# A change to a kernel

A Trainium2 kernel in raw Bass. Each change is traced through the code before it is run; then its result is given, and at the end why.

## The inputs

From the reference program:

~~~python
kernel_name = 'mk_perceiver_d1_seqx_r8_c9bd00'
~~~

The reference program's inputs, by name, type and shape:

~~~text
x: float32 [16, 32, 512]
ctx_4096: float32 [16, 512, 512]
L0_xattn_Wq: float32 [512, 512]
L0_xattn_Wk: float32 [512, 128]
L0_xattn_Wv: float32 [512, 128]
L0_xattn_Wo: float32 [512, 512]
L0_attn_Wq: float32 [512, 512]
L0_attn_Wk: float32 [512, 128]
L0_attn_Wv: float32 [512, 128]
L0_attn_Wo: float32 [512, 512]
L0_ffn_weight_q3: int8 [8192, 12]
L0_ffn_weight_norm: float32 [8192, 1]
L0_ffn_bias: float32 [512]
~~~

## The kernel

This version passes the check below. Parts that the changes do not touch are left out, as marked.

~~~python
from contextlib import ExitStack
import numpy as np
import concourse.bass as bass
from concourse import mybir
from concourse.alu_op_type import AluOpType as ALU
F32 = mybir.dt.float32
F32R = mybir.dt.float32r
BF16 = mybir.dt.bfloat16
I32 = mybir.dt.int32
U8 = mybir.dt.uint8
ACT = mybir.ActivationFunctionType
AX = mybir.AxisListType.X
P = 128
B, S, D, KEYS = 16, 32, 512, 512
HEADS, G, HD = 32, 8, 16
R = HEADS // G
KV = G * HD
C = D // P
KT = KEYS // P
TOK = B * S
TILES = TOK // P
BPT = P // S
GS = 32
SCALE = float(HD) ** -0.5
EPS = 1e-5
MASKED = -1e30
NGRP = D * TILES // GS
NTRIP = NGRP * GS // 8
CHUNKED = ("residual1", "queries", "keys_values")
STEPS = [(step, c) for step in ("residual1", "normalise1", "transpose1", "queries", "keys_values", "heads_to_columns",
# ... lines 31 to 33 left out
SPLIT_AT = {(14, 1): 0, (14, 2): 1, (14, 4): 2, (14, 5): 3, (14, 6): 4, (14, 7): 5}
EARLY = {(14, 3): [(0, 0)], (14, 5): [(1, 0)], (14, 7): [(2, 0)], (15, 0): [(3, 0), (4, 0)],
# ... lines 36 to 40 left out
LATE = [(0, 3), (1, 3), (2, 3), (3, 3), (6, 2), (7, 2), (8, 2), (4, 3), (9, 2), (10, 2), (5, 3), (11, 2), (12, 2),
# ... lines 42 to 45 left out
K_PART = (0, 0, 0, 1, 1, 2)
Q_PART = (0, 1, 2, 0, 1, 0)
SLOTS = len(K_PART)
STACK = SLOTS * HD
HALF = G // 2
MROWS = 3 * HALF
ROWS = STACK + MROWS
VW = HD + 1
TILE = 32
def constants():
# ... lines 56 to 59 left out
    rope = np.tile(rope, (P // S, 1, 1)).astype(np.float32)
# ... lines 61 to 71 left out
def perceiver(nc, x_d, ctx_d, xwq_d, xwk_d, xwv_d, xwo_d, swq_d, swk_d, swv_d, swo_d, q3_d, norm_d, bias_d,
# ... lines 73 to 75 left out
    with ExitStack() as ctx:
        def sb(name, shape, dt=F32):
            return ctx.enter_context(nc.sbuf_tensor(name, shape, dt))
        def sem(name):
            return ctx.enter_context(nc.semaphore(name))
        ident = sb("ident_sb", [P, P])
        ident_h = sb("ident_h", [P, P], BF16)
# ... lines 83 to 91 left out
        cx = sb("cx", [P, 2, KT, D])
        cT_h = sb("cT_h", [P, C, KEYS], F32R)
        cT_l = sb("cT_l", [P, C, KEYS], F32R)
        kparts = sb("kparts", [P, 2, 3, KEYS], BF16)
        kres = sb("kres", [P, KEYS])
        vT = sb("vT", [P, KEYS])
# ... lines 98 to 100 left out
        zeros = sb("zeros", [P, KEYS], BF16)
        negmax = sb("negmax", [P, 2, G])
        maxres = sb("maxres", [P, 2, HALF])
        mparts = sb("mparts", [P, 2, 3, HALF], BF16)
        rden = sb("rden", [P, 2, G])
        o_raw = sb("o_raw", [P, 2, P])
        o_sb = sb("o_sb", [P, 2, G, HD])
        oT = sb("oT", [P, TILES, R, P])
# ... lines 109 to 159 left out
        def bank(name):
            return ctx.enter_context(nc.psum_tensor(name, [P, 512], F32))
        b_t = bank("b_t")
        b_x = bank("b_x")
        b_k = bank("b_k")
        b_v = bank("b_v")
        b_s = bank("b_s")
        b_c = [bank(f"b_c{i}") for i in range(2)]
        b_d = bank("b_d")
        b_y = (b_t, b_s)
        bank_x, bank_y = (b_k, b_t, b_c[0], b_x), (b_v, b_s, b_c[1], b_d)
        names = """wkv_loaded consts_loaded ident_loaded x_loaded xwq_loaded sel_loaded packed_loaded
            wkv_high wkv_split identh_ready ones_ready ctx_transposed ctx_high ctx_low k_summed v_chunk k_high k_res
            k_mid k_low vT_ready v_transposed v_ready s_ready max_ready mpart_high mpart_res mpart_mid mpart_ready
            m_transposed mrows_ready st_ready exp_ready pv_ready oraw_ready oraw_transposed rden_ready o_ready o_transposed oT_ready
            ln1_step ln1_var ln1_std xh_ready xh_transposed xhT_ready q_summed q_high q_res q_mid q_low
            wq_ordered zeros_ready unpack_step unpacked w_scaled w_step w_ready w_transposed wT_high wT_ready swq_high swq_ready swkv_high swkv_ready pv_zero weights_loaded swkv_loaded swq_loaded tail_weights_loaded
            wo_summed x1_ready xn_transposed xnT_high xnT_ready
            sq_summed sq_turned q_rot_ready skv_summed sk_turned v2_ready k_rot_ready q_transposed q2T_ready spread_ready
            v_spread vbd_ready k_transposed k2T_ready kbd_ready ss_summed smax_ready ss_shifted p2_ready ssum_ready rsum_ready
# ... lines 180 to 182 left out
        (wkv_loaded, consts_loaded, ident_loaded, x_loaded, xwq_loaded, sel_loaded, packed_loaded,
         wkv_high, wkv_split, identh_ready, ones_ready, ctx_transposed, ctx_high, ctx_low, k_summed, v_chunk, k_high, k_res,
         k_mid, k_low, vT_ready, v_transposed, v_ready, s_ready, max_ready, mpart_high, mpart_res, mpart_mid, mpart_ready,
         m_transposed, mrows_ready, st_ready, exp_ready, pv_ready, oraw_ready, oraw_transposed, rden_ready, o_ready, o_transposed, oT_ready,
         ln1_step, ln1_var, ln1_std, xh_ready, xh_transposed, xhT_ready, q_summed, q_high, q_res, q_mid, q_low,
         wq_ordered, zeros_ready, unpack_step, unpacked, w_scaled, w_step, w_ready, w_transposed, wT_high, wT_ready, swq_high, swq_ready, swkv_high, swkv_ready, pv_zero, weights_loaded, swkv_loaded, swq_loaded, tail_weights_loaded,
         wo_summed, x1_ready, xn_transposed, xnT_high, xnT_ready,
         sq_summed, sq_turned, q_rot_ready, skv_summed, sk_turned, v2_ready, k_rot_ready, q_transposed, q2T_ready, spread_ready,
         v_spread, vbd_ready, k_transposed, k2T_ready, kbd_ready, ss_summed, smax_ready, ss_shifted, p2_ready, ssum_ready, rsum_ready,
# ... lines 192 to 195 left out
        ctx_loaded = [sem(f"ctx_loaded{i}") for i in range(2)]
        kstack_loaded = [sem(f"kstack_loaded{i}") for i in range(4)]
        qstack_loaded = [sem(f"qstack_loaded{i}") for i in range(4)]
        FIRST, LAST, TRIPS = -2, B + 1, 3
        def slots(eng, slot, start, after=None):
            for n in range(FIRST, start):
                slot(n, 0)
                if after is not None:
                    after(n)
            with eng.Fori(0, TRIPS) as trip:
                for n in range(start, start + 4):
                    slot(n, trip)
            for n in range(start + 4 * TRIPS, LAST + 1):
                slot(n, 0)
        def looped(trip):
            return not isinstance(trip, int)
        def live(m, trip):
            return looped(trip) or 0 <= m < B
        def wait(eng, semaphore, per, m, extra, trip):
            base = per * m + extra
            if looped(trip):
                assert base >= 0
                eng.wait_ge(semaphore, 4 * per * trip + base)
            elif base > 0:
                eng.wait_ge(semaphore, base)
        def wait_ring(eng, semaphores, m, trip, dmas=1):
            ring = len(semaphores)
            base = 16 * dmas * (m // ring + 1)
            if looped(trip):
                eng.wait_ge(semaphores[m % ring], 16 * dmas * (4 // ring) * trip + base)
            elif m >= 0:
                eng.wait_ge(semaphores[m % ring], base)
        def splits_keys(n, g, trip):
            if not looped(trip) and (n, g) in ((-1, 7), (0, 0)):
                return g == 7
            return g == 0 and live(n + 1, trip)
        def count(eng, semaphore, value):
            if value > 0:
                eng.wait_ge(semaphore, value)
# ... lines 235 to 242 left out
        def early(n, g, steps):
            for number, t in EARLY.get((n, g), ()):
                take(number, t, steps)
        def late(steps):
            for number, t in LATE:
                take(number, t, steps)
        block = ctx.enter_context(nc.Block())
        @block.sync
        def _(sp):
            def load_ctx(m, trip):
                sp.dma_start(cx[:, m % 2], ctx_d[4 * trip + m].rearrange("(p a) d -> p a d", a=KT)).then_inc(ctx_loaded[m % 2], 16)
            def stack_keys(m, part):
                for s in range(SLOTS):
                    if K_PART[s] == part:
                        sp.dma_start(kstack[HD * s:HD * s + HD, m % 4], kparts[:, m % 2, part]).then_inc(kstack_loaded[m % 4], 16)
# ... lines 258 to 274 left out
            def slot(n, trip):
                if not looped(trip):
                    load_weights(n)
                m = n + 1
                if looped(trip):
                    through, passed, transposed, split = (
                        sp.snap(step * trip + base) for step, base in
                        ((4 * G, max(1, G * (n - 2))), (4 * G, G * (n - 1)), (4 * C, C * m + C), (4, m + 1)))
                else:
                    through, passed, transposed, split = max(1, G * (n - 2)), G * (n - 1), C * m + C, m + 1
                if live(m, trip):
                    if looped(trip) or n >= 1:
                        sp.wait_ge(st_ready, through)
                    if not looped(trip) and m in (2, 3):
                        sp.wait_ge(unpacked, 1)
                    for part, done in enumerate((k_high, k_mid, k_low)):
                        sp.wait_ge(done, split)
                        stack_keys(m, part)
                        if part == 1 and live(n + 3, trip):
                            sp.wait_ge(ctx_transposed, transposed)
                            load_ctx(n + 3, trip)
                if live(n + 2, trip) and (looped(trip) or n >= 0):
                    if looped(trip) or n > 1:
                        sp.wait_ge(st_ready, passed)
                    stack_queries(n + 2, trip)
# ... lines 300 to 324 left out
        @block.gpsimd
        def _(pool):
            nc.gpsimd.memset(vaug[:, :, :, :, HD:VW], 1.0).then_inc(ones_ready, 1)
            nc.gpsimd.memset(zeros[:], 0.0).then_inc(zeros_ready, 1)
            pool.wait_ge(zeros_ready, 1)
            def key_parts(m, trip):
                wait(pool, k_res, 1, m, 1, trip)
                wait_ring(pool, kstack_loaded, m - 2, trip, SLOTS)
# ... lines 333 to 346 left out
            def slot(n, trip):
                if live(n - 1, trip):
                    max_parts(n - 1, 1, trip)
                if splits_keys(n, 0, trip):
                    key_parts(n + 1, trip)
                if live(n, trip):
                    max_parts(n, 0, trip)
                for g in range(G):
                    early(n, g, steps)
# ... lines 356 to 394 left out
        def _(act):
# ... lines 396 to 402 left out
            def key_high(m, trip):
                wait(act, k_summed, 1, m, 1, trip)
                wait_ring(act, kstack_loaded, m - 2, trip, SLOTS)
                nc.scalar.activation(kparts[:, m % 2, 0], b_k[:], ACT.Copy).then_inc(k_high, 1)
            def max_rows(m, half, trip):
                wait(act, m_transposed, 2, m, half + 1, trip)
                nc.scalar.activation(qstack[STACK:ROWS, m % 4, HALF * half:HALF * half + HALF],
                                     b_x[STACK:ROWS, 0:P // 2].bitcast(BF16).unsqueeze(1).to_broadcast([MROWS, HALF, P]),
                                     ACT.Copy).then_inc(mrows_ready, 1)
            def slot(n, trip):
                for g in range(G):
                    if splits_keys(n, g, trip):
                        key_high(n + 1 + g // 7, trip)
                    if g == 1 and live(n + 1, trip):
                        m = n + 1
                        wait(act, v_chunk, C, m, C, trip)
                        wait(act, v_transposed, 1, m, 0, trip)
                        nc.scalar.activation(vT[:], b_v[:], ACT.Copy).then_inc(vT_ready, 1)
                    if g % 2 == 0 and live(n + 2, trip):
                        m, c = n + 2, g // 2
                        wait(act, ctx_transposed, C, m, c + 1, trip)
                        wait(act, v_chunk, C, m - 1, c + 1, trip)
                        nc.scalar.activation(cT_h[:, c], b_t[:], ACT.Copy).then_inc(ctx_high, 1)
                        if not looped(trip):
                            head(n, g)
                    if g == 2 and live(n - 1, trip):
                        max_rows(n - 1, 1, trip)
                    if live(n - 1, trip):
                        m = n - 1
                        wait(act, st_ready, G, m, g + 1, trip)
                        wait(act, pv_ready, 2, m - 1, g // HALF + 1, trip)
                        nc.scalar.activation(pT[:, g], b_c[g % 2][:].rearrange("p (a n) -> p a n", a=KT),
                                             ACT.Exp, scale=SCALE).then_inc(exp_ready, 1)
                    if g == 2 and live(n - 2, trip):
                        m = n - 2
                        wait(act, pv_ready, 2, m, 2, trip)
                        wait(act, oraw_transposed, 1, m, 0, trip)
                        nc.scalar.activation(o_raw[:], b_d[:, 0:2 * P].rearrange("p (h n) -> p h n", h=2), ACT.Copy).then_inc(oraw_ready, 1)
                    if g == 7 and live(n, trip):
                        max_rows(n, 0, trip)
                    if (n, g) == (-1, 7):
                        for c in range(C):
                            act.wait_ge(w_transposed, c + 1)
                            nc.scalar.activation(wT_h[:, c], b_y[c % 2][:], ACT.Copy).then_inc(wT_high, 1)
                    if (n, g) in SPLIT_AT:
                        split_weights(SPLIT_AT[n, g])
                    early(n, g, steps)
# ... lines 450 to 490 left out
            def head(n, g):
                if (n, g) == (-2, 4):
                    act.wait_ge(ln1_var, 1)
                    nc.scalar.activation(rstd[:], mv[:, :, 1], ACT.Sqrt).then_inc(ln1_std, 1)
                if (n, g) == (-2, 6):
                    act.wait_ge(xwq_loaded, 16)
                    for c in (2, 3):
                        nc.scalar.activation(wq_dg[:, c].rearrange("p r (d g) -> p r d g", g=G),
                                             xwq[:, c].rearrange("p (g r d) -> p r d g", g=G, r=R), ACT.Copy).then_inc(wq_ordered, 1)
                    for t in range(TILES):
                        act.wait_ge(xh_transposed, t + 1)
                        nc.scalar.activation(xhT[:, :, P * t:P * t + P], (b_x, b_s, *b_c)[t][:].rearrange("p (c n) -> p c n", c=C),
                                             ACT.Copy).then_inc(xhT_ready, 1)
                if n == -1:
                    for r in (g // 2,):
                        act.wait_ge(q_summed, r + 1)
                        nc.scalar.activation(qparts[:, 0, :, r], b_c[r % 2][:].rearrange("p (b t) -> p b t", t=S),
                                             ACT.Copy).then_inc(q_high, 1)
                        act.wait_ge(q_res, r + 1)
                        nc.scalar.activation(qparts[:, 1, :, r], xh[:, r].rearrange("p (b t) -> p b t", t=S), ACT.Copy).then_inc(q_mid, 1)
# ... lines 511 to 519 left out
        def _(dve):
# ... lines 521 to 524 left out
                                    wkv_h[:, 0].rearrange("p c (d g) -> p c d g", g=G).bitcast(F32), ALU.subtract).then_inc(wkv_split, 1)
            nc.vector.tensor_tensor(wkv_l[:, 1], wkv_raw[:, 1], wkv_h[:, 1].bitcast(F32), ALU.subtract).then_inc(wkv_split, 1)
            def normalise(m, trip):
                acc = b_d[:, 2 * P:].rearrange("p (g v) -> p g v", v=TILE)
                wait(dve, oraw_transposed, 1, m, 1, trip)
                nc.vector.reciprocal(rden[:, m % 2], acc[:, :, HD]).then_inc(rden_ready, 1)
                wait(dve, rden_ready, 1, m, 1, trip)
                nc.vector.tensor_tensor(o_sb[:, m % 2], acc[:, :, 0:HD],
                                        rden[:, m % 2].unsqueeze(2).to_broadcast([P, G, HD]), ALU.mult).then_inc(o_ready, 1)
            def slot(n, trip):
                for g in range(G):
                    if live(n, trip):
                        wait(dve, s_ready, G, n, g + 1, trip)
                        if g % HALF == 0:
                            wait(dve, mpart_res, 2, n - 2, g // HALF + 1, trip)
                        nc.vector.tensor_reduce(negmax[:, n % 2, g:g + 1], b_s[:], AX, ALU.max, negate=True).then_inc(max_ready, 1)
                    if g == 6 and live(n - 2, trip):
                        m = n - 2
                        wait(dve, o_transposed, 1, m, 1, trip)
                        tile = m // BPT + trip
                        nc.vector.tensor_copy(oT[:, tile, :, S * (m % BPT):S * (m % BPT) + S],
                                              b_x[:, 0:P].rearrange("p (r t) -> p r t", r=R)).then_inc(oT_ready, 1)
                    if splits_keys(n, g, trip):
                        m = n + 1 + g // 7
                        wait(dve, k_high, 1, m, 1, trip)
                        wait(dve, k_low, 1, m - 1, 1, trip)
                        nc.vector.tensor_tensor(kres[:], b_k[:], kparts[:, m % 2, 0], ALU.subtract).then_inc(k_res, 1)
                    if g % 2 == 0 and live(n + 2, trip):
                        m, c = n + 2, g // 2
                        wait(dve, ctx_high, C, m, c + 1, trip)
                        nc.vector.tensor_tensor(cT_l[:, c], b_t[:], cT_h[:, c].bitcast(F32), ALU.subtract).then_inc(ctx_low, 1)
                        if not looped(trip):
                            head(n, g)
                    if g == 4 and live(n + 1, trip):
                        m = n + 1
                        wait(dve, v_transposed, 1, m, 1, trip)
                        nc.vector.tensor_copy(vaug[:, m % 4, :, :, 0:HD],
                                              b_x[:].rearrange("p (a g d) -> p a g d", a=KT, g=G)).then_inc(v_ready, 1)
                    if g == 3 and live(n - 2, trip):
                        normalise(n - 2, trip)
                    if (n, g) == (-1, 7):
                        for c in range(C):
                            dve.wait_ge(wT_high, c + 1)
                            nc.vector.tensor_tensor(wT_l[:, c], b_y[c % 2][:], wT_h[:, c].bitcast(F32), ALU.subtract).then_inc(wT_ready, 1)
                    if (n, g) in SPLIT_AT:
                        split_weights(SPLIT_AT[n, g])
                    early(n, g, steps)
            def unpack(piece):
                SHR, SHL, AND, OR = ALU.logical_shift_right, ALU.logical_shift_left, ALU.bitwise_and, ALU.bitwise_or
# ... lines 574 to 704 left out
            late(steps)
        @block.tensor
        def _(pe):
            def ctx_chunk(m, c, trip):
                if c == 0:
                    wait_ring(pe, ctx_loaded, m, trip)
                wait(pe, ctx_low, C, m, c, trip)
                for a in range(KT):
                    last = nc.tensor.transpose(b_t[:, P * a:P * a + P], cx[:, m % 2, a, P * c:P * c + P], ident[:])
                last.then_inc(ctx_transposed, 1)
            def project(m, which, c, trip):
                wait(pe, ctx_low, C, m, c + 1, trip)
                if c == 0:
                    wait(pe, vT_ready if which else k_res, 1, m, 0, trip)
                out = (b_k, b_v)[which][:]
                nc.tensor.matmul(out, wkv_h[:, which, c], cT_h[:, c], start=(c == 0), stop=False)
                nc.tensor.matmul(out, wkv_l[:, which, c], cT_h[:, c], start=False, stop=False)
                last = nc.tensor.matmul(out, wkv_h[:, which, c], cT_l[:, c], start=False, stop=(c == C - 1))
                if which == 1:
                    last.then_inc(v_chunk, 1)
                elif c == C - 1:
                    last.then_inc(k_summed, 1)
            def max_rows(m, half, trip):
                wait(pe, mpart_ready, 2, m, half + 1, trip)
                nc.tensor.transpose(b_x[STACK:ROWS, 0:P // 2].bitcast(BF16),
                                    mparts[:, half].rearrange("p k j -> p (k j)"), ident_h[:]).then_inc(m_transposed, 1)
            def times_v(m, half, trip):
                wait(pe, exp_ready, G, m, HALF * (half + 1), trip)
                if half == 0:
                    wait(pe, v_ready, 1, m, 1, trip)
                    wait(pe, o_ready, 1, m, 0, trip)
                    if not looped(trip) and m == 0:
                        pe.wait_ge(pv_zero, 1)
                for a in range(KT):
                    for j in range(HALF):
                        g = HALF * half + j
                        last = nc.tensor.matmul(b_d[TILE * j:TILE * j + VW, P * half:P * half + P], vaug[:, m % 4, a, g],
                                                pT[:, g, a], start=(a == 0), stop=(a == KT - 1))
                last.then_inc(pv_ready, 1)
            def slot(n, trip):
                for g in range(G):
# ... lines 746 to 749 left out
                        wait(pe, max_ready, G, n, g, trip)
                        nc.tensor.matmul(b_s[:], qstack[0:STACK, n % 4, g], kstack[0:STACK, n % 4, g],
                                         start=True, stop=True).then_inc(s_ready, 1)
                    if g == 0 and live(n + 2, trip):
                        ctx_chunk(n + 2, 0, trip)
                    if live(n - 1, trip):
                        m = n - 1
                        wait(pe, exp_ready, G, m, g - 1, trip)
# ... lines 758 to 767 left out
                    if g == 6 and live(n - 1, trip):
                        times_v(n - 1, 0, trip)
                    if g == 2 and live(n - 1, trip):
                        wait(pe, mrows_ready, 2, n - 1, 1, trip)
                        max_rows(n - 1, 1, trip)
                    if g == 3 and live(n + 1, trip):
                        m = n + 1
                        wait(pe, vT_ready, 1, m, 1, trip)
                        if live(n - 1, trip):
                            wait(pe, mrows_ready, 2, n - 1, 2, trip)
                        for a in range(KT):
                            last = nc.tensor.transpose(b_x[:, P * a:P * a + P], vT[:, P * a:P * a + P], ident[:])
                        last.then_inc(v_transposed, 1)
                    if g == 3 and live(n - 2, trip):
                        m = n - 2
                        wait(pe, oraw_ready, 1, m, 1, trip)
                        for half in range(2):
                            last = nc.tensor.transpose(b_d[:, P * (2 + half):P * (3 + half)], o_raw[:, half], ident[:])
                        last.then_inc(oraw_transposed, 1)
                    if not looped(trip) and n == -2 and g == 1:
                        pe.wait_ge(wkv_split, 2)
                    if g % 2 and live(n + 2, trip) and n != -1:
                        if g < 7:
                            ctx_chunk(n + 2, g // 2 + 1, trip)
                        project(n + 2, 0, g // 2, trip)
                    if g == 5 and live(n - 2, trip):
                        m = n - 2
                        if live(n + 1, trip):
                            wait(pe, v_ready, 1, n + 1, 1, trip)
                        elif live(n - 1, trip):
                            wait(pe, mrows_ready, 2, n - 1, 2, trip)
                        wait(pe, o_ready, 1, m, 1, trip)
                        nc.tensor.transpose(b_x[:, 0:P], o_sb[:, m % 2].rearrange("p g d -> p (g d)"), ident[:]).then_inc(o_transposed, 1)
                    if g == 6 and live(n, trip):
                        if live(n + 1, trip):
                            wait(pe, v_ready, 1, n + 1, 1, trip)
                        if live(n - 2, trip):
                            wait(pe, oT_ready, 1, n - 2, 1, trip)
                        if not looped(trip) and n == 0:
                            pe.wait_ge(identh_ready, 1)
                            pe.wait_ge(sel_loaded, 64)
                        max_rows(n, 0, trip)
                    if g == 0 and live(n + 1, trip):
                        project(n + 1, 1, C - 1, trip)
                    if g in (2, 4, 6) and live(n + 2, trip) and n != -1:
                        project(n + 2, 1, g // 2 - 1, trip)
                    if not looped(trip):
                        head(n, g)
                    early(n, g, steps)
# ... lines 817 to 826 left out
            def residual1(t, r):
                pe.wait_ge(oT_ready, BPT * (t + 1))
                if t == 0 and r == 0:
                    pe.wait_ge(weights_loaded, 16 * G)
                    pe.wait_ge(tail_weights_loaded, 16 * G)
                for semaphore, value in ((wT_ready, C), (wT_ready, C), (exp_ready, G * B))[t:t + 1]:
                    pe.wait_ge(semaphore, value)
                last = nc.tensor.matmul(bank_x[t][:], oT[:, t, r], wo[:, r], start=(r == 0), stop=(r == R - 1))
                if r == R - 1:
                    last.then_inc(wo_summed, 1)
            def transpose_rows(t, norm):
                pe.wait_ge(xn_ready[norm], t + 1)
                for semaphore, value in ((vT_ready, B), (max_ready, G * B), (exp_ready, G * B))[t:t + 1] if norm == 0 else ():
                    pe.wait_ge(semaphore, value)
                for c in range(C):
                    last = nc.tensor.transpose((bank_y, bank_x)[norm][t][:, P * c:P * c + P], xn[:, t, P * c:P * c + P], ident[:])
                last.then_inc((xn_transposed, xn2_transposed)[norm], 1)
# ... lines 844 to 890 left out
                                                vbd[:, t, b, KV // 2 * h:KV // 2 * (h + 1)], pT2[:, t, b, h], start=True, stop=True)
                last.then_inc(so_summed, 1)
            def residual2(t):
                pe.wait_ge(o2T_ready, t + 1)
                rows_by(lambda r: o2T[:, t, r].rearrange("p b t -> p (b t)"), lambda r: swo[:, r], R, bank_y[t][:], swo_summed)
            def feed_forward(t):
                pe.wait_ge(xnT2_ready, t + 1)
# ... lines 898 to 905 left out
                         transpose2=lambda t: transpose_rows(t, 1), feed_forward=feed_forward)
            def head(n, g):
                if (n, g) == (-2, 7):
                    for t in range(TILES):
                        pe.wait_ge(xh_ready, t + 1)
                        for c in range(C):
                            last = nc.tensor.transpose((b_x, b_s, *b_c)[t][:, P * c:P * c + P], xh[:, t, P * c:P * c + P], ident[:])
                        last.then_inc(xh_transposed, 1)
                if n == -1 and g % 2 == 0:
                    r = g // 2
                    if r > 0:
                        ctx_chunk(1, r, 0)
                    pe.wait_ge(xhT_ready, TILES)
                    pe.wait_ge(wq_ordered, C)
                    count(pe, q_res, r - 1)
                    for c in range(C):
                        last = nc.tensor.matmul(b_c[r % 2][:], wq_dg[:, c, r], xhT[:, c], start=(c == 0), stop=(c == C - 1))
                    last.then_inc(q_summed, 1)
                if (n, g) == (-1, 7):
                    for which, chunks in ((0, C), (1, C - 1)):
                        for c in range(chunks):
                            project(1, which, c, 0)
                    pe.wait_ge(w_ready, 1)
                    pe.wait_ge(ctx_low, 2 * C)
                    for c in range(C):
                        count(pe, wT_ready, c - 1)
                        for t in range(TILES):
                            at = D * t + P * c
                            last = nc.tensor.transpose(b_y[c % 2][:, P * t:P * t + P], wnat[:, at:at + P], ident[:])
                        last.then_inc(w_transposed, 1)
                    pe.wait_ge(wT_ready, C)
            pe.wait_ge(ident_loaded, 16)
            slots(pe, slot, 2)
            late(steps)
_INS = ["x", "ctx_4096", "L0_xattn_Wq", "L0_xattn_Wk", "L0_xattn_Wv", "L0_xattn_Wo", "L0_attn_Wq", "L0_attn_Wk",
        "L0_attn_Wv", "L0_attn_Wo", "L0_ffn_weight_q3", "L0_ffn_weight_norm", "L0_ffn_bias"]
def kernel(**inputs):
# ... lines 943 to 952 left out
    for name, a in arrays.items():
        feeds[f"in_{name}_dram"] = a
        args.append(nc.dram_tensor(f"in_{name}_dram", a.shape, _mybir.dt.from_np(a.dtype), kind="ExternalInput").ap())
    out = nc.dram_tensor("out_dram", (B, S, D), F32, kind="ExternalOutput").ap()
# ... lines 957 to 960 left out
~~~

## The check

Each version is built for the chip and then run in the instruction-level simulator with its race detector on. The run must end, and the outputs must be finite and agree with the reference within bounds. A version can fail by a data race, a semaphore race, a deadlock, NaN or inf, wrong values, a read of memory that it has not written, or a refusal by the build. The simulator fills memory that was never written with NaN and refuses most reads of bytes that still belong to an earlier tile.

## Change 1, to the kernel above

~~~diff
--- before.py
+++ after.py
@@ -101,7 +101,8 @@
         zeros = sb("zeros", [P, KEYS], BF16)
         negmax = sb("negmax", [P, 2, G])
         maxres = sb("maxres", [P, 2, HALF])
-        mparts = sb("mparts", [P, 2, 3, HALF], BF16)
+        mwide = sb("mwide", [P, 2, P], BF16)
+        mparts = mwide[:, :, STACK:ROWS].rearrange("p h (k j) -> p h k j", k=3)
         rden = sb("rden", [P, 2, G])
         o_raw = sb("o_raw", [P, 2, P])
         o_sb = sb("o_sb", [P, 2, G, HD])
@@ -166,14 +167,18 @@
         b_s = bank("b_s")
         b_c = [bank(f"b_c{i}") for i in range(2)]
         b_d = bank("b_d")
-        b_y = (b_t, b_s)
+        b_y = (b_x, b_s)
+        b_tx = (b_t, b_x)
+        o_rows = b_d[:, 2 * P:4 * P]
+        o_cols = b_d[:, 2 * P:3 * P]
+        m_rows = b_d[:, 3 * P:3 * P + P // 2].bitcast(BF16)
         bank_x, bank_y = (b_k, b_t, b_c[0], b_x), (b_v, b_s, b_c[1], b_d)
         names = """wkv_loaded consts_loaded ident_loaded x_loaded xwq_loaded sel_loaded packed_loaded
             wkv_high wkv_split identh_ready ones_ready ctx_transposed ctx_high ctx_low k_summed v_chunk k_high k_res
             k_mid k_low vT_ready v_transposed v_ready s_ready max_ready mpart_high mpart_res mpart_mid mpart_ready
             m_transposed mrows_ready st_ready exp_ready pv_ready oraw_ready oraw_transposed rden_ready o_ready o_transposed oT_ready
             ln1_step ln1_var ln1_std xh_ready xh_transposed xhT_ready q_summed q_high q_res q_mid q_low
-            wq_ordered zeros_ready unpack_step unpacked w_scaled w_step w_ready w_transposed wT_high wT_ready swq_high swq_ready swkv_high swkv_ready pv_zero weights_loaded swkv_loaded swq_loaded tail_weights_loaded
+            wq_ordered zeros_ready mwide_ready unpack_step unpacked w_scaled w_step w_ready w_transposed wT_high wT_ready swq_high swq_ready swkv_high swkv_ready pv_zero weights_loaded swkv_loaded swq_loaded tail_weights_loaded
             wo_summed x1_ready xn_transposed xnT_high xnT_ready
             sq_summed sq_turned q_rot_ready skv_summed sk_turned v2_ready k_rot_ready q_transposed q2T_ready spread_ready
             v_spread vbd_ready k_transposed k2T_ready kbd_ready ss_summed smax_ready ss_shifted p2_ready ssum_ready rsum_ready
@@ -185,7 +190,7 @@
          k_mid, k_low, vT_ready, v_transposed, v_ready, s_ready, max_ready, mpart_high, mpart_res, mpart_mid, mpart_ready,
          m_transposed, mrows_ready, st_ready, exp_ready, pv_ready, oraw_ready, oraw_transposed, rden_ready, o_ready, o_transposed, oT_ready,
          ln1_step, ln1_var, ln1_std, xh_ready, xh_transposed, xhT_ready, q_summed, q_high, q_res, q_mid, q_low,
-         wq_ordered, zeros_ready, unpack_step, unpacked, w_scaled, w_step, w_ready, w_transposed, wT_high, wT_ready, swq_high, swq_ready, swkv_high, swkv_ready, pv_zero, weights_loaded, swkv_loaded, swq_loaded, tail_weights_loaded,
+         wq_ordered, zeros_ready, mwide_ready, unpack_step, unpacked, w_scaled, w_step, w_ready, w_transposed, wT_high, wT_ready, swq_high, swq_ready, swkv_high, swkv_ready, pv_zero, weights_loaded, swkv_loaded, swq_loaded, tail_weights_loaded,
          wo_summed, x1_ready, xn_transposed, xnT_high, xnT_ready,
          sq_summed, sq_turned, q_rot_ready, skv_summed, sk_turned, v2_ready, k_rot_ready, q_transposed, q2T_ready, spread_ready,
          v_spread, vbd_ready, k_transposed, k2T_ready, kbd_ready, ss_summed, smax_ready, ss_shifted, p2_ready, ssum_ready, rsum_ready,
@@ -197,15 +202,15 @@
         kstack_loaded = [sem(f"kstack_loaded{i}") for i in range(4)]
         qstack_loaded = [sem(f"qstack_loaded{i}") for i in range(4)]
         FIRST, LAST, TRIPS = -2, B + 1, 3
-        def slots(eng, slot, start, after=None):
+        def slots(eng, slot, start, after=None, trips=TRIPS):
             for n in range(FIRST, start):
                 slot(n, 0)
                 if after is not None:
                     after(n)
-            with eng.Fori(0, TRIPS) as trip:
+            with eng.Fori(0, trips) as trip:
                 for n in range(start, start + 4):
                     slot(n, trip)
-            for n in range(start + 4 * TRIPS, LAST + 1):
+            for n in range(start + 4 * trips, LAST + 1):
                 slot(n, 0)
         def looped(trip):
             return not isinstance(trip, int)
@@ -277,22 +282,20 @@
                     load_weights(n)
                 m = n + 1
                 if looped(trip):
-                    through, passed, transposed, split = (
+                    passed, transposed, split = (
                         sp.snap(step * trip + base) for step, base in
-                        ((4 * G, max(1, G * (n - 2))), (4 * G, G * (n - 1)), (4 * C, C * m + C), (4, m + 1)))
+                        ((4 * G, max(1, G * (n - 1))), (4 * C, C * m + C), (4, m + 1)))
                 else:
-                    through, passed, transposed, split = max(1, G * (n - 2)), G * (n - 1), C * m + C, m + 1
+                    passed, transposed, split = G * (n - 1), C * m + C, m + 1
+                if live(n + 3, trip) and (looped(trip) or n >= -1):
+                    sp.wait_ge(ctx_transposed, transposed)
+                    load_ctx(n + 3, trip)
                 if live(m, trip):
-                    if looped(trip) or n >= 1:
-                        sp.wait_ge(st_ready, through)
                     if not looped(trip) and m in (2, 3):
                         sp.wait_ge(unpacked, 1)
                     for part, done in enumerate((k_high, k_mid, k_low)):
                         sp.wait_ge(done, split)
                         stack_keys(m, part)
-                        if part == 1 and live(n + 3, trip):
-                            sp.wait_ge(ctx_transposed, transposed)
-                            load_ctx(n + 3, trip)
                 if live(n + 2, trip) and (looped(trip) or n >= 0):
                     if looped(trip) or n > 1:
                         sp.wait_ge(st_ready, passed)
@@ -325,7 +328,9 @@
         @block.gpsimd
         def _(pool):
             nc.gpsimd.memset(vaug[:, :, :, :, HD:VW], 1.0).then_inc(ones_ready, 1)
+            nc.gpsimd.memset(mwide[:], 0.0).then_inc(mwide_ready, 1)
             nc.gpsimd.memset(zeros[:], 0.0).then_inc(zeros_ready, 1)
+            pool.wait_ge(mwide_ready, 1)
             pool.wait_ge(zeros_ready, 1)
             def key_parts(m, trip):
                 wait(pool, k_res, 1, m, 1, trip)
@@ -407,25 +412,25 @@
             def max_rows(m, half, trip):
                 wait(act, m_transposed, 2, m, half + 1, trip)
                 nc.scalar.activation(qstack[STACK:ROWS, m % 4, HALF * half:HALF * half + HALF],
-                                     b_x[STACK:ROWS, 0:P // 2].bitcast(BF16).unsqueeze(1).to_broadcast([MROWS, HALF, P]),
+                                     m_rows[STACK:ROWS].unsqueeze(1).to_broadcast([MROWS, HALF, P]),
                                      ACT.Copy).then_inc(mrows_ready, 1)
             def slot(n, trip):
                 for g in range(G):
                     if splits_keys(n, g, trip):
                         key_high(n + 1 + g // 7, trip)
-                    if g == 1 and live(n + 1, trip):
+                    if g % 2 == 0 and live(n + 2, trip):
+                        m, c = n + 2, g // 2
+                        wait(act, ctx_transposed, C, m, c + 1, trip)
+                        wait(act, v_chunk, C, m - 1, c + 1, trip)
+                        nc.scalar.activation(cT_h[:, c], b_tx[c % 2][:], ACT.Copy).then_inc(ctx_high, 1)
+                        if not looped(trip):
+                            head(n, g)
+                    if g == 2 and live(n + 1, trip):
                         m = n + 1
                         wait(act, v_chunk, C, m, C, trip)
                         wait(act, v_transposed, 1, m, 0, trip)
                         nc.scalar.activation(vT[:], b_v[:], ACT.Copy).then_inc(vT_ready, 1)
-                    if g % 2 == 0 and live(n + 2, trip):
-                        m, c = n + 2, g // 2
-                        wait(act, ctx_transposed, C, m, c + 1, trip)
-                        wait(act, v_chunk, C, m - 1, c + 1, trip)
-                        nc.scalar.activation(cT_h[:, c], b_t[:], ACT.Copy).then_inc(ctx_high, 1)
-                        if not looped(trip):
-                            head(n, g)
-                    if g == 2 and live(n - 1, trip):
+                    if g == 3 and live(n - 1, trip):
                         max_rows(n - 1, 1, trip)
                     if live(n - 1, trip):
                         m = n - 1
@@ -433,11 +438,17 @@
                         wait(act, pv_ready, 2, m - 1, g // HALF + 1, trip)
                         nc.scalar.activation(pT[:, g], b_c[g % 2][:].rearrange("p (a n) -> p a n", a=KT),
                                              ACT.Exp, scale=SCALE).then_inc(exp_ready, 1)
-                    if g == 2 and live(n - 2, trip):
+                    if g == 3 and live(n - 2, trip):
                         m = n - 2
                         wait(act, pv_ready, 2, m, 2, trip)
                         wait(act, oraw_transposed, 1, m, 0, trip)
                         nc.scalar.activation(o_raw[:], b_d[:, 0:2 * P].rearrange("p (h n) -> p h n", h=2), ACT.Copy).then_inc(oraw_ready, 1)
+                    if g == 7 and live(n - 2, trip):
+                        m = n - 2
+                        wait(act, o_transposed, 1, m, 1, trip)
+                        tile = m // BPT + trip
+                        nc.scalar.activation(oT[:, tile, :, S * (m % BPT):S * (m % BPT) + S],
+                                             o_cols.rearrange("p (r t) -> p r t", r=R), ACT.Copy).then_inc(oT_ready, 1)
                     if g == 7 and live(n, trip):
                         max_rows(n, 0, trip)
                     if (n, g) == (-1, 7):
@@ -525,7 +536,7 @@
                                     wkv_h[:, 0].rearrange("p c (d g) -> p c d g", g=G).bitcast(F32), ALU.subtract).then_inc(wkv_split, 1)
             nc.vector.tensor_tensor(wkv_l[:, 1], wkv_raw[:, 1], wkv_h[:, 1].bitcast(F32), ALU.subtract).then_inc(wkv_split, 1)
             def normalise(m, trip):
-                acc = b_d[:, 2 * P:].rearrange("p (g v) -> p g v", v=TILE)
+                acc = o_rows.rearrange("p (g v) -> p g v", v=TILE)
                 wait(dve, oraw_transposed, 1, m, 1, trip)
                 nc.vector.reciprocal(rden[:, m % 2], acc[:, :, HD]).then_inc(rden_ready, 1)
                 wait(dve, rden_ready, 1, m, 1, trip)
@@ -538,12 +549,6 @@
                         if g % HALF == 0:
                             wait(dve, mpart_res, 2, n - 2, g // HALF + 1, trip)
                         nc.vector.tensor_reduce(negmax[:, n % 2, g:g + 1], b_s[:], AX, ALU.max, negate=True).then_inc(max_ready, 1)
-                    if g == 6 and live(n - 2, trip):
-                        m = n - 2
-                        wait(dve, o_transposed, 1, m, 1, trip)
-                        tile = m // BPT + trip
-                        nc.vector.tensor_copy(oT[:, tile, :, S * (m % BPT):S * (m % BPT) + S],
-                                              b_x[:, 0:P].rearrange("p (r t) -> p r t", r=R)).then_inc(oT_ready, 1)
                     if splits_keys(n, g, trip):
                         m = n + 1 + g // 7
                         wait(dve, k_high, 1, m, 1, trip)
@@ -552,15 +557,15 @@
                     if g % 2 == 0 and live(n + 2, trip):
                         m, c = n + 2, g // 2
                         wait(dve, ctx_high, C, m, c + 1, trip)
-                        nc.vector.tensor_tensor(cT_l[:, c], b_t[:], cT_h[:, c].bitcast(F32), ALU.subtract).then_inc(ctx_low, 1)
+                        nc.vector.tensor_tensor(cT_l[:, c], b_tx[c % 2][:], cT_h[:, c].bitcast(F32), ALU.subtract).then_inc(ctx_low, 1)
                         if not looped(trip):
                             head(n, g)
-                    if g == 4 and live(n + 1, trip):
+                    if g == 3 and live(n + 1, trip):
                         m = n + 1
                         wait(dve, v_transposed, 1, m, 1, trip)
                         nc.vector.tensor_copy(vaug[:, m % 4, :, :, 0:HD],
-                                              b_x[:].rearrange("p (a g d) -> p a g d", a=KT, g=G)).then_inc(v_ready, 1)
-                    if g == 3 and live(n - 2, trip):
+                                              b_v[:].rearrange("p (a g d) -> p a g d", a=KT, g=G)).then_inc(v_ready, 1)
+                    if g == 4 and live(n - 2, trip):
                         normalise(n - 2, trip)
                     if (n, g) == (-1, 7):
                         for c in range(C):
@@ -705,17 +710,24 @@
             late(steps)
         @block.tensor
         def _(pe):
-            def ctx_chunk(m, c, trip):
-                if c == 0:
-                    wait_ring(pe, ctx_loaded, m, trip)
-                wait(pe, ctx_low, C, m, c, trip)
-                for a in range(KT):
-                    last = nc.tensor.transpose(b_t[:, P * a:P * a + P], cx[:, m % 2, a, P * c:P * c + P], ident[:])
-                last.then_inc(ctx_transposed, 1)
+            def ctx_part(m, c, a, trip):
+                if a == 0:
+                    if c == 0:
+                        wait_ring(pe, ctx_loaded, m, trip)
+                    wait(pe, ctx_low, C, m, c - 1, trip)
+                    if not looped(trip) and (m, c) == (1, 1):
+                        pe.wait_ge(xhT_ready, 1)
+                piece = nc.tensor.transpose(b_tx[c % 2][:, P * a:P * a + P], cx[:, m % 2, a, P * c:P * c + P], ident[:])
+                if a == KT - 1:
+                    piece.then_inc(ctx_transposed, 1)
+            def ctx_ahead(n, g, second, trip):
+                m, c = (n + 2, g // 2 + 1) if g < 6 else (n + 3, 0)
+                if live(m, trip):
+                    ctx_part(m, c, 2 * (g % 2) + second, trip)
             def project(m, which, c, trip):
                 wait(pe, ctx_low, C, m, c + 1, trip)
                 if c == 0:
-                    wait(pe, vT_ready if which else k_res, 1, m, 0, trip)
+                    wait(pe, v_ready if which else k_res, 1, m, 0, trip)
                 out = (b_k, b_v)[which][:]
                 nc.tensor.matmul(out, wkv_h[:, which, c], cT_h[:, c], start=(c == 0), stop=False)
                 nc.tensor.matmul(out, wkv_l[:, which, c], cT_h[:, c], start=False, stop=False)
@@ -726,8 +738,8 @@
                     last.then_inc(k_summed, 1)
             def max_rows(m, half, trip):
                 wait(pe, mpart_ready, 2, m, half + 1, trip)
-                nc.tensor.transpose(b_x[STACK:ROWS, 0:P // 2].bitcast(BF16),
-                                    mparts[:, half].rearrange("p k j -> p (k j)"), ident_h[:]).then_inc(m_transposed, 1)
+                wait(pe, mrows_ready, 2, m, half, trip)
+                nc.tensor.transpose(m_rows, mwide[:, half], ident_h[:]).then_inc(m_transposed, 1)
             def times_v(m, half, trip):
                 wait(pe, exp_ready, G, m, HALF * (half + 1), trip)
                 if half == 0:
@@ -735,6 +747,8 @@
                     wait(pe, o_ready, 1, m, 0, trip)
                     if not looped(trip) and m == 0:
                         pe.wait_ge(pv_zero, 1)
+                else:
+                    wait(pe, oT_ready, 1, m, 0, trip)
                 for a in range(KT):
                     for j in range(HALF):
                         g = HALF * half + j
@@ -750,8 +764,10 @@
                         wait(pe, max_ready, G, n, g, trip)
                         nc.tensor.matmul(b_s[:], qstack[0:STACK, n % 4, g], kstack[0:STACK, n % 4, g],
                                          start=True, stop=True).then_inc(s_ready, 1)
-                    if g == 0 and live(n + 2, trip):
-                        ctx_chunk(n + 2, 0, trip)
+                    if not looped(trip) and (n, g) == (FIRST, 0):
+                        for a in range(KT):
+                            ctx_part(0, 0, a, trip)
+                    ctx_ahead(n, g, 0, trip)
                     if live(n - 1, trip):
                         m = n - 1
                         wait(pe, exp_ready, G, m, g - 1, trip)
@@ -768,49 +784,37 @@
                     if g == 6 and live(n - 1, trip):
                         times_v(n - 1, 0, trip)
                     if g == 2 and live(n - 1, trip):
-                        wait(pe, mrows_ready, 2, n - 1, 1, trip)
                         max_rows(n - 1, 1, trip)
                     if g == 3 and live(n + 1, trip):
-                        m = n + 1
-                        wait(pe, vT_ready, 1, m, 1, trip)
+                        wait(pe, vT_ready, 1, n + 1, 1, trip)
+                        for a in range(KT):
+                            last = nc.tensor.transpose(b_v[:, P * a:P * a + P], vT[:, P * a:P * a + P], ident[:])
+                        last.then_inc(v_transposed, 1)
+                    if g == 4 and live(n - 2, trip):
+                        m = n - 2
+                        wait(pe, oraw_ready, 1, m, 1, trip)
+                        wait(pe, oT_ready, 1, m, 0, trip)
                         if live(n - 1, trip):
                             wait(pe, mrows_ready, 2, n - 1, 2, trip)
-                        for a in range(KT):
-                            last = nc.tensor.transpose(b_x[:, P * a:P * a + P], vT[:, P * a:P * a + P], ident[:])
-                        last.then_inc(v_transposed, 1)
-                    if g == 3 and live(n - 2, trip):
-                        m = n - 2
-                        wait(pe, oraw_ready, 1, m, 1, trip)
                         for half in range(2):
-                            last = nc.tensor.transpose(b_d[:, P * (2 + half):P * (3 + half)], o_raw[:, half], ident[:])
+                            last = nc.tensor.transpose(o_rows[:, P * half:P * half + P], o_raw[:, half], ident[:])
                         last.then_inc(oraw_transposed, 1)
-                    if not looped(trip) and n == -2 and g == 1:
-                        pe.wait_ge(wkv_split, 2)
-                    if g % 2 and live(n + 2, trip) and n != -1:
-                        if g < 7:
-                            ctx_chunk(n + 2, g // 2 + 1, trip)
-                        project(n + 2, 0, g // 2, trip)
-                    if g == 5 and live(n - 2, trip):
-                        m = n - 2
-                        if live(n + 1, trip):
-                            wait(pe, v_ready, 1, n + 1, 1, trip)
-                        elif live(n - 1, trip):
-                            wait(pe, mrows_ready, 2, n - 1, 2, trip)
-                        wait(pe, o_ready, 1, m, 1, trip)
-                        nc.tensor.transpose(b_x[:, 0:P], o_sb[:, m % 2].rearrange("p g d -> p (g d)"), ident[:]).then_inc(o_transposed, 1)
+                    if g == 6 and live(n - 2, trip):
+                        wait(pe, o_ready, 1, n - 2, 1, trip)
+                        nc.tensor.transpose(o_cols, o_sb[:, n % 2].rearrange("p g d -> p (g d)"), ident[:]).then_inc(o_transposed, 1)
                     if g == 6 and live(n, trip):
-                        if live(n + 1, trip):
-                            wait(pe, v_ready, 1, n + 1, 1, trip)
-                        if live(n - 2, trip):
-                            wait(pe, oT_ready, 1, n - 2, 1, trip)
                         if not looped(trip) and n == 0:
                             pe.wait_ge(identh_ready, 1)
+                            pe.wait_ge(mwide_ready, 1)
                             pe.wait_ge(sel_loaded, 64)
                         max_rows(n, 0, trip)
-                    if g == 0 and live(n + 1, trip):
-                        project(n + 1, 1, C - 1, trip)
-                    if g in (2, 4, 6) and live(n + 2, trip) and n != -1:
-                        project(n + 2, 1, g // 2 - 1, trip)
+                    if not looped(trip) and n == -2 and g == 2:
+                        pe.wait_ge(wkv_split, 2)
+                    if g < 2 and live(n + 1, trip):
+                        project(n + 1, 1, 2 + g, trip)
+                    if g >= 2 and live(n + 2, trip) and n != -1:
+                        project(n + 2, *((0, 0), (0, 1), (1, 0), (0, 2), (1, 1), (0, 3))[g - 2], trip)
+                    ctx_ahead(n, g, 1, trip)
                     if not looped(trip):
                         head(n, g)
                     early(n, g, steps)
@@ -828,7 +832,6 @@
                 pe.wait_ge(oT_ready, BPT * (t + 1))
                 if t == 0 and r == 0:
                     pe.wait_ge(weights_loaded, 16 * G)
-                    pe.wait_ge(tail_weights_loaded, 16 * G)
                 for semaphore, value in ((wT_ready, C), (wT_ready, C), (exp_ready, G * B))[t:t + 1]:
                     pe.wait_ge(semaphore, value)
                 last = nc.tensor.matmul(bank_x[t][:], oT[:, t, r], wo[:, r], start=(r == 0), stop=(r == R - 1))
@@ -836,7 +839,7 @@
                     last.then_inc(wo_summed, 1)
             def transpose_rows(t, norm):
                 pe.wait_ge(xn_ready[norm], t + 1)
-                for semaphore, value in ((vT_ready, B), (max_ready, G * B), (exp_ready, G * B))[t:t + 1] if norm == 0 else ():
+                for semaphore, value in ((v_ready, B), (max_ready, G * B), (exp_ready, G * B))[t:t + 1] if norm == 0 else ():
                     pe.wait_ge(semaphore, value)
                 for c in range(C):
                     last = nc.tensor.transpose((bank_y, bank_x)[norm][t][:, P * c:P * c + P], xn[:, t, P * c:P * c + P], ident[:])
@@ -891,6 +894,8 @@
                                                 vbd[:, t, b, KV // 2 * h:KV // 2 * (h + 1)], pT2[:, t, b, h], start=True, stop=True)
                 last.then_inc(so_summed, 1)
             def residual2(t):
+                if t == 0:
+                    pe.wait_ge(tail_weights_loaded, 16 * G)
                 pe.wait_ge(o2T_ready, t + 1)
                 rows_by(lambda r: o2T[:, t, r].rearrange("p b t -> p (b t)"), lambda r: swo[:, r], R, bank_y[t][:], swo_summed)
             def feed_forward(t):
@@ -906,6 +911,7 @@
                          transpose2=lambda t: transpose_rows(t, 1), feed_forward=feed_forward)
             def head(n, g):
                 if (n, g) == (-2, 7):
+                    pe.wait_ge(ctx_low, C)
                     for t in range(TILES):
                         pe.wait_ge(xh_ready, t + 1)
                         for c in range(C):
@@ -913,8 +919,6 @@
                         last.then_inc(xh_transposed, 1)
                 if n == -1 and g % 2 == 0:
                     r = g // 2
-                    if r > 0:
-                        ctx_chunk(1, r, 0)
                     pe.wait_ge(xhT_ready, TILES)
                     pe.wait_ge(wq_ordered, C)
                     count(pe, q_res, r - 1)
@@ -922,7 +926,7 @@
                         last = nc.tensor.matmul(b_c[r % 2][:], wq_dg[:, c, r], xhT[:, c], start=(c == 0), stop=(c == C - 1))
                     last.then_inc(q_summed, 1)
                 if (n, g) == (-1, 7):
-                    for which, chunks in ((0, C), (1, C - 1)):
+                    for which, chunks in ((0, C), (1, 2)):
                         for c in range(chunks):
                             project(1, which, c, 0)
                     pe.wait_ge(w_ready, 1)
@@ -935,7 +939,7 @@
                         last.then_inc(w_transposed, 1)
                     pe.wait_ge(wT_ready, C)
             pe.wait_ge(ident_loaded, 16)
-            slots(pe, slot, 2)
+            slots(pe, slot, 2, trips=2)
             late(steps)
 _INS = ["x", "ctx_4096", "L0_xattn_Wq", "L0_xattn_Wk", "L0_xattn_Wv", "L0_xattn_Wo", "L0_attn_Wq", "L0_attn_Wk",
         "L0_attn_Wv", "L0_attn_Wo", "L0_ffn_weight_q3", "L0_ffn_weight_norm", "L0_ffn_bias"]
~~~

### Trace

1. Hunks in order:
- `mparts` becomes columns 96..107 of `mwide` [128,2,128] bf16.
- `b_y` becomes (b_x, b_s). `b_tx` is (b_t, b_x). `o_rows`, `o_cols` and `m_rows` are columns 256..511, 256..383 and 384..447 of `b_d`.
- `mwide_ready` is added, and `slots` gains `trips`.
- SP: `load_ctx` moves to the slot's start, and the `through` wait goes.
- Pool: memset of `mwide`.
- ACT: `max_rows` reads `b_d`; vT moves to g 2, max_rows(n-1,1) and o_raw to g 3; the oT copy arrives at g 7.
- DVE: the oT copy leaves, vaug reads `b_v` at g 3, normalise moves to g 4.
- PE: context transposes go in quarters to two banks, v transposes into `b_v`, all o and max rows into `b_d`; the projections are re-spread and the loop has 2 trips.
- Tail: `tail_weights_loaded` moves to `residual2`, and `v_ready` replaces `vT_ready`.
- Head: a `ctx_low` wait is added, and the V chunks at (-1,7) drop to two.

2. Shapes of `m_rows`. 64 fp32 words are 128 bf16 columns, and the transpose of `mwide[:, half]` [128,128] gives [128,128]. Columns 96..107 land on partitions 96..107, which are `STACK:ROWS`, and dtypes match. The other columns come from the memset; Pool waits `mwide_ready`, and PE waits it at n = 0 before `max_rows(0,0)`. Even unit-step bf16 pairs suit the PSUM transpose rule in the Trainium skill's PSUM page. The body of `max_parts` is left out.

3. Can PE start a context chunk over one still being read? `wait(pe, ctx_low, C, m, c - 1, trip)`: for m=4, c=2 it waits 17, so chunks through (4,0) are finished, and that is the last b_t user. For c=1 it waits 16, through (3,3) in b_x. For c=0 it waits 15, through (3,2) in b_t. Quarters: g 0,1 give chunk 1, g 2,3 chunk 2, g 4,5 chunk 3, g 6,7 chunk (n+3,0); each pair of calls gives indices 0,1 then 2,3. All four exist and only the last increments. Closed.

4. Does b_x in the head collide? At (-2,7) PE waits `ctx_low` 4, so (0,1) and (0,3) have left b_x. xh goes there; (1,1) waits `xhT_ready` 1, ACT's read of that bank. At (-1,7) `ctx_low` 8 precedes the w transposes into b_x, and `wT_ready` C precedes (2,1) in slot 0. (2,0) sits in b_t meanwhile, which explains the new `b_y`. Closed.

5. Projections. V of batch n+2: c=0 at g 4, c=1 at g 6, c=2 and 3 in the next slot at g 0, 1. K: g 2, 3, 5, 7. ACT vT at g 2 waits all four v chunks; PE's g 3 transposes into `b_v` wait `vT_ready`; DVE vaug reads; V c=0 at g 4 waits `v_ready` n+2. The accumulation group is therefore never cut by a transpose in its bank. cT_h chunk c is replaced after `v_chunk`, and K's chunk c precedes V's on PE. For n=-1 the head does K 0..3 and V 0,1 of batch 1; slot 0 does V 2,3. Counts agree.

6. `b_d` in a middle slot, n=6, since now three engines use it all through. g 2: max_rows(5,1) waits mrows 11, after ACT's read of (5,0) and its earlier oT copy. ACT g 3 reads after m_transposed 12, then o_raw. PE g 4 waits oraw_ready 5, oT_ready 4, mrows 12, then transposes. DVE normalises. PE g 6 `times_v(5,0)` waits o_ready 5, then o_cols, then max_rows(6,0).

7. Can max_rows(6,0) write `b_d` while ACT copies o_cols? `o_transposed` alone permits that. But ACT at g 7 first issues exp of (5,7), which waits st_ready 48; that score matmul is in PE's g 7, behind max_rows(6,0). The Trainium skill's TensorE page says matmuls complete in program order, and ACT's queue is strict FIFO. So ACT's copy starts after that write. At n=16 and 17 there is no max_rows(n,0). Closed for n = 2..15.

8. Second half of times_v: the call is left out. It gains `oT_ready` m, so the copy of n-3 is done; ACT's later read of max rows (n-1,0) is covered if the score matmul waits mrows, whose lines are partly left out but whose operand is those very rows. At n=1, times_v(0,0) waits exp 4, behind ACT's max_rows(0,1) in its FIFO. The accumulation runs a=0..3 without a transpose between, so the bank's cleared bits do not cut it. `pv_zero` is waited only in slot 1, after max_rows(0,0) has used the bank; its writer is left out, so no conflict can be read from the printed lines.

9. SP without `through`: kstack slot of batch n+1 was read by batch n-3. The preceding SP slot already waits `passed` G*(n-2), the same count, before its stack_queries; at n=3 that is 8. The first possible reuse is there. The `max(1, ...)` makes the loop wait 1, 33, 65 in place of 0, 32, 64: st(4,0) in PE slot 5 needs nothing SP issues later. `load_ctx(n+3)` waits transposes through batch n+1, the same cx half. Closed.

10. Trip counts. PE loop n=2..9 in two trips, so n+3 is at most 12; n=10..17 are plain and `live` drops batch 16. Smallest looped bases are 0 (oT_ready at n=2), legal for the assert. ACT's `m // BPT + trip`: its pv_ready wait 2*(n-2)+1 forces a loop start of at least 2, and its n+2 work at most 2, so tile is 0 + trip.

11. Cycles? Slot n, g 3: PE needs vT (ACT g 2) and ctx_low chunk 1 (DVE g 2, ACT g 2, PE g 1). g 4: oraw from ACT g 3, needing score g 3, already issued. g 6: o_ready from DVE g 4, needing PE g 4. g 7: ctx_low chunk 3 from DVE and ACT g 6. Slot -1: q heads follow the same descending order, and ctx 2's load needs only ctx_transposed 4. No cycle.

12. Tail. b_v waits `v_ready` 16; b_x and b_t had their last chunks consumed in slot 13; b_d follows oT_ready 16. `tail_weights_loaded` now precedes swo; the loads are left out, but wo keeps `weights_loaded`.

13. Forecast: the riskiest access is PE's m_rows write beside ACT's o_cols read in `b_d`, closed by the exp wait on `st_ready`. The remaining doubt is the unseen `pv_zero` writer. No printed line fails, so a pass is expected.

Verdict before the run: it passes the check (chance of passing: 80 in 100).

### Result

The version passed the check. It also gave the right result on a Trainium2 chip.

## Why change 1 passed

A near version failed with a data race:

~~~text
PsumBankConflict: PSUM bank conflict (core 0): PE WRITE(b_d) and the earlier Activation READ(b_d) both use PSUM bank 7, partitions 0-31, and nothing orders them: the earlier instruction is Activation instruction #322 and engine PE is only synchronized with Activation instructions through #321.
Prior Instruction I-1313 : ACT Activation wait:S[o_transposed]>=15 out=[dt.float32@oT_set+1600:[[2048, 128], [128, 4], [1, 32]]] in=[dt.float32@b_d_set+256:[[512, 128], [1, 128]], 0, 1, 0] func=ActivationFunctionType.Copy  update:S[oT_ready]++1
[cut]
~~~

From that version to this one:

~~~diff
--- before.py
+++ after.py
@@ -748,4 +748,6 @@
                     if not looped(trip) and m == 0:
                         pe.wait_ge(pv_zero, 1)
+                else:
+                    wait(pe, oT_ready, 1, m, 0, trip)
                 for a in range(KT):
                     for j in range(HALF):
~~~

The tightest place is bank `b_d`, where the change puts the o columns and the max rows beside the attention sums and the o rows, which were already there. ACT now copies `o_cols` at g 7, after its exp for that slot. `times_v(m, 1)` already waits for the exps of batch m, but that count is raised before the copy.

In the near version, `S[o_transposed]>=15` and the target `oT_set+1600` (1536 + 64) name batch 14, copied in slot 16. PE is synchronized "only" through #321, and the unordered read is #322. The PE write is not named; it is likely the first matmuls of `times_v(15, 1)`, on partitions 0-31. In earlier slots ACT's `max_rows(n, 0)` follows the copy and raises `mrows_ready`. A wait of PE on that count ahead of the next `times_v(m, 1)` covers the copy; it is likely the wait of the score matmuls, whose lines are left out. Slot 16 has no such max rows.

The added `wait(pe, oT_ready, 1, m, 0, trip)` asks for 15 at m = 15, so the copies of batches 0 to 14 are complete before the write. The deciding rule, that two engines may not use one bank and quadrant unordered, comes from the message and agrees with the Trainium skill's PSUM page. The near version's effect on a chip was not run.

The trace in hindsight. The forecast was right. Step 8 decided it, by noting that the second half "gains `oT_ready` m, so the copy of n-3 is done"; in slot 17 that is batch 14, the one in the message. The step did not say why earlier slots were safer. Step 7 closed a neighbouring pair for n = 2 to 15 and rightly set 16 and 17 apart. Step 13 ranked that pair as riskiest, while the near run broke on the one in step 8. Step 8 rested on the left-out call of `times_v(m, 1)` and on score waits only partly printed; step 7 also placed the score matmul from left-out lines. The pass in the check settles the `pv_zero` doubt for the simulator, and the right result was also seen on the chip.

To carry over. When a PSUM read moves to another engine's queue and shares a bank with later matmuls, check that each later writer waits on that read's own semaphore or on a count that covers it, especially in the last slots where a later instruction's count no longer covers it.
